# A change to a kernel

A Trainium2 kernel in raw Bass. Each change is traced through the code before it is run; then its result is given, and at the end why.

## The inputs

The reference program's inputs, by name, type and shape:

~~~text
x: float32 [16, 256, 512]
ctx_1024: float32 [16, 256, 256]
fside_BxSx2_0: float32 [16, 256, 2]
g_xattn: float32 [1]
g_ffn: float32 [1]
L0_xattn_Wq: float32 [512, 512]
L0_xattn_Wkv: float32 [256, 1024]
L0_xattn_Wout: float32 [512, 512]
L0_xattn_bout: float32 [512]
L0_ffn_gate_w: float32 [512, 8]
L0_ffn_up_w: float32 [512, 2048]
L0_ffn_down_w: float32 [2048, 512]
L0_ffn_expert_weight: float32 [512, 512]
L0_ffn_ln_gamma: float32 [512]
L0_ffn_ln_beta: float32 [512]
~~~

## The kernel

This version passes the check below. Parts that the changes do not touch are left out, as marked.

~~~python
from contextlib import ExitStack
import numpy as np
import concourse.bass as bass
from concourse import mybir
from concourse.alu_op_type import AluOpType as ALU
F32 = mybir.dt.float32
F32R = mybir.dt.float32r
ACT = mybir.ActivationFunctionType
AX = mybir.AxisListType
P = 128
B, S, D = 16, 256, 512
CD = 256
NH, HD = 32, 16
INTER, NEXP = 2048, 8
EPS = 1e-5
ROPE_BASE = 10000.0
POS = 2
HALF = HD // POS // 2
ANG = POS * HALF
TT = S // P
KC = D // P
CC = CD // P
NT = B * TT
STEPS = NH // 2
GROUPS = NH // 4
SCALE = 1.0 / float(np.sqrt(HD))
MC = INTER // P
BLK = 512
NB = B * S // BLK
UT = BLK // P
INC = 16
Q_PARTS = (0, 1, 0)
K_PARTS = (0, 0, 1)
ROWS_A = 3 * HD
ROWS_B = ROWS_A + 2
STACK_DMAS = 2 * len(Q_PARTS) * 2
PASSES = ((0, 0), (1, 0), (0, 1))
PREP_JOBS = ("K0", "X0", "Q0", "kT0", "qT0", "X1", "Q1", "K1", "qT1", "kT1")
PREP_SPLITS = tuple(job for job in PREP_JOBS if job[0] == "X" or job[1] == "T")
ROPES = tuple(job for job in PREP_JOBS if job[0] in "QK")
MID_JOBS = ("m0", "V0", "V1", "m1")
V_DONE = MID_JOBS.index("V1") + 1
POOL_ORDER = (0, "K0", "Q0", 1, "Q1", "K1")
TAIL_JOBS = ("a00", "a10", "a01", "a11", "aT0", "O0", "aT1", "O1")
LN_AT = (0, 5)
LATE = (0, 0, 0, 0, 0, 0, 0, 0, 0, 0, 0, 0, 0, 0, 0, 0)
SLOTS = {
    (0, 1): ["p:K0"], (1, 0): ["t:a01"], (1, 1): ["p:X0"], (2, 0): ["t:a11"], (2, 1): ["p:Q0<"],
    (3, 0): ["n:m1"], (3, 1): ["p:Q0"], (4, 0): ["t:aT0"], (4, 1): ["p:kT0"], (5, 0): ["p:qT0"],
    (5, 1): ["t:O0<"], (6, 0): ["p:X1"], (6, 1): ["t:O0"], (7, 1): ["p:Q1<"], (8, 0): ["t:aT1"],
    (8, 1): ["p:Q1"], (9, 0): ["m:m0"], (9, 1): ["p:K1"], (10, 0): ["p:qT1"], (10, 1): ["t:O1<"],
    (11, 0): ["p:kT1"], (11, 1): ["t:O1"], (12, 1): ["m:V0"], (13, 0): ["h:a00"], (13, 1): ["m:V1"],
    (14, 0): ["h:a10"],
}
def jobs_of(kinds):
    return [(x[0], x[2:]) for at in sorted(SLOTS) for x in SLOTS[at] if x[0] in kinds and x[-1] != "<"]
assert [x for _, x in jobs_of("p")] == list(PREP_JOBS)
assert jobs_of("th") == [("t", x) for x in TAIL_JOBS[2:]] + [("h", x) for x in TAIL_JOBS[:2]]
assert jobs_of("mn") == [("n", MID_JOBS[-1])] + [("m", x) for x in MID_JOBS[:-1]]
CUT = [x[2:-1] for items in SLOTS.values() for x in items if x[-1] == "<"]
def some(count):
    return not isinstance(count, int) or count > 0
def within(b):
    return not isinstance(b, int) or 0 <= b < B
def flamingo_gated(nc, x, ctxT, posT, g_x, g_f, wq, wkv, wout, bout, gate, up, down, wexp, gamma, beta, out):
    xt_d = x.rearrange("b (t p) d -> (b t) p d", p=P)
    out_d = out.rearrange("b (t p) d -> (b t) p d", p=P)
    ctx_d = ctxT.rearrange("b (c p) s -> b p c s", p=P)
    qk_d = [[[nc.dram_tensor(f"{x}T_{'hl'[part]}_{par}", [D, S], F32, kind="Internal").ap() for part in range(2)]
             for x in "qk"] for par in range(2)]
    x1_d = nc.dram_tensor("x1_scratch", [NT, P, D], F32, kind="Internal").ap()
    with ExitStack() as stack:
        def sem(name):
            return stack.enter_context(nc.semaphore(name))
        def bank(name, shape):
            return stack.enter_context(nc.psum_tensor(name, shape, F32))
        pA = bank("pA", [P, 2, 512])
        pB = bank("pB", [P, 2, 512])
        pO = bank("pO", [P, 512])
        pP = bank("pP", [P, 512])
        pM = bank("pM", [P, 512])
        pT = bank("pT", [P, 512])
        acc = [pA[:, 0, :], pA[:, 1, :], pB[:, 0, :], pB[:, 1, :]]
        pU = [pO[:, :], pP[:, :]]
        pE = pM[:, :]
        pX = pT[:, :]
        def keep(name, shape, dt=F32):
            return stack.enter_context(nc.sbuf_tensor(name, shape, dt))
        ident = keep("ident", [P, P])
        g_att = keep("g_att", [P, 1])
        g_ffn = keep("g_ffn", [P, 1])
        neg_half = keep("neg_half", [P, 1])
        stats = keep("stats", [P, 6])
        meanvar = keep("meanvar", [P, 2])
        var_eps = keep("var_eps", [P, 1])
        rstd = keep("rstd", [P, 1])
        first = ExitStack()
        def sb1(name, shape, dt=F32):
            return first.enter_context(nc.sbuf_tensor(name, shape, dt))
        wq_s = [sb1(f"wq{i}", [P, KC, D], F32R) for i in range(2)]
        wk_s = [sb1(f"wk{i}", [P, CC, D], F32R) for i in range(2)]
        wv_s = [sb1(f"wv{i}", [P, CC, D], F32R) for i in range(2)]
        wo_s = [sb1(f"wo{i}", [P, KC, D], F32R) for i in range(2)]
        st_q = [sb1(f"stq{i}", [P, STEPS, S], F32R) for i in range(2)]
        st_k = [sb1(f"stk{i}", [P, STEPS, S], F32R) for i in range(2)]
        qT = [sb1(f"qT{i}", [P, KC, S], F32R) for i in range(2)]
        kT = [sb1(f"kT{i}", [P, KC, S], F32R) for i in range(2)]
        probs = sb1("probs", [P, 4, 2, TT, S])
        v_s = [sb1(f"v{i}", [P, TT, NH, HD + 1]) for i in range(2)]
        ctx_raw = sb1("ctx_raw", [P, CC, S])
        ctx_s = [[sb1(f"ctx{i}{j}", [P, CC, S], F32R) for j in range(2)] for i in range(2)]
        xin = [sb1(f"xin{i}", [P, D]) for i in range(2)]
        xn = sb1("xn", [P, D])
        xnT = [sb1(f"xnT{i}", [P, KC, P], F32R) for i in range(2)]
        rot = {"Q": sb1("rot_q", [P, D]), "K": sb1("rot_k", [P, D])}
# ... lines 116 to 134 left out
        def sb2(name, shape, dt=F32):
            return second.enter_context(nc.sbuf_tensor(name, shape, dt))
        up_s = [sb2(f"up{i}", [P, KC, INTER], F32R) for i in range(2)]
        dn_s = [sb2(f"dn{i}", [P, MC, D], F32R) for i in range(2)]
        ex_s = [sb2(f"ex{i}", [P, KC, D], F32R) for i in range(2)]
        gt_s = [sb2(f"gt{i}", [P, KC, NEXP], F32R) for i in range(2)]
        gt_raw = sb2("gt_raw", [P, KC, NEXP])
        fT = [[sb2(f"fT{i}{j}", [P, KC, BLK], F32R) for j in range(2)] for i in range(2)]
        relu = [sb2(f"relu{i}", [P, BLK]) for i in range(2)]
        hid = [[sb2(f"hid{i}{j}", [P, BLK], F32R) for j in range(2)] for i in range(2)]
        fx = sb2("fx", [P, D])
        fres = sb2("fres", [P, D])
        y_s = sb2("y_s", [P, UT, D])
        g_gamma = sb2("g_gamma", [P, D])
        g_beta = sb2("g_beta", [P, D])
        gl = sb2("gl", [NEXP, BLK])
        glT = sb2("glT", [P, UT, NEXP])
        top = sb2("top", [P, UT, 8])
        route = [sb2(f"route{i}", [P, UT]) for i in range(2)]
        second.close()
        ident_made = sem("ident_made")
        consts_made = sem("consts_made")
        k_ones = sem("k_ones")
        o_zeroed = sem("o_zeroed")
        passed = sem("passed")
        small_in = sem("small_in")
        w_raw = [sem(f"w_raw{k}") for k in range(4)]
        w_hi = sem("w_hi")
        w_lo = sem("w_lo")
        gates_made = sem("gates_made")
        bias_made = sem("bias_made")
        setup = sem("setup")
        trig = sem("trig")
        tables = sem("tables")
        x_in = [sem(f"x_in{t}") for t in range(2)]
        ctx_in = sem("ctx_in")
        ctx_split = sem("ctx_split")
        st_made = sem("st_made")
        mv_made = sem("mv_made")
        ve_made = sem("ve_made")
        rstd_made = sem("rstd_made")
        xn_made = sem("xn_made")
        p_done = sem("p_done")
        p_taken = sem("p_taken")
        p_hi = sem("p_hi")
        roped = sem("roped")
        turned_out = sem("turned_out")
        st_in = [sem(f"st_in{h}") for h in range(2)]
        a_done = sem("a_done")
        max_done = sem("max_done")
        m_done = sem("m_done")
        m_taken = sem("m_taken")
        m_hi = sem("m_hi")
        m_in = sem("m_in")
        b_done = sem("b_done")
        exp_done = sem("exp_done")
        av_done = sem("av_done")
        av_taken = sem("av_taken")
        t_done = sem("t_done")
        t_taken = sem("t_taken")
        t_hi = sem("t_hi")
        rd_made = sem("rd_made")
        res_in = [sem(f"res_in{t}") for t in range(2)]
        res_made = sem("res_made")
        x1_made = sem("x1_made")
        x1_out = [sem(f"x1_out{t}") for t in range(2)]
        f_small = sem("f_small")
        gb_made = sem("gb_made")
        gt_hi = sem("gt_hi")
        gt_lo = sem("gt_lo")
        fx_in = sem("fx_in")
        fxn_made = sem("fxn_made")
        x_done = sem("x_done")
        x_taken = sem("x_taken")
        x_hi = sem("x_hi")
        top_made = sem("top_made")
        route_made = sem("route_made")
        u_done = sem("u_done")
        relu_made = sem("relu_made")
        hid_hi = sem("hid_hi")
        sq_made = sem("sq_made")
        hid_lo = sem("hid_lo")
        d_done = sem("d_done")
        e_done = sem("e_done")
        e_taken = sem("e_taken")
        y_made = sem("y_made")
        z_made = sem("z_made")
        fres_in = sem("fres_in")
        fin = sem("fin")
        out_made = sem("out_made")
        out_out = [sem(f"out_out{u}") for u in range(UT)]
        chunks = []
# ... lines 227 to 232 left out
        for c in range(KC):
            chunks.append((wout[c * P:(c + 1) * P, :], wo_s, c))
        W1 = len(chunks)
        up_d = up.rearrange("(c p) n -> p c n", p=P)
        ffn_chunks = []
        for m in range(MC):
            ffn_chunks += [("up", m), ("dn", m)]
            if m >= 7 and m < 7 + KC:
                ffn_chunks.append(("ex", m - 7))
        chunk_no = {key: W1 + k for k, key in enumerate(ffn_chunks)}
        w_early = ffn_chunks[:5]
        def w_at(m):
            return ffn_chunks[5 + 3 * m:5 + 3 * (m + 1)]
        def ffn_chunk(key):
            kind, m = key
            if kind == "up":
                return up_d[:, :, m * P:(m + 1) * P], [w[:, :, m * P:(m + 1) * P] for w in up_s]
            if kind == "dn":
                return down[m * P:(m + 1) * P, :], [w[:, m, :] for w in dn_s]
            return wexp[m * P:(m + 1) * P, :], [w[:, m, :] for w in ex_s]
        def raw2(k, key):
            r = y_s[:, k % 4, :]
            return r.rearrange("p (c n) -> p c n", c=KC) if key[0] == "up" else r
        def alone(eng):
            eng.sem_inc(passed, 1)
        block = stack.enter_context(nc.Block())
        def phase1(eng, iteration, ahead=0):
            for i in range(-2, 2):
                iteration(i, i)
            with eng.Fori(0, (B - 4) // 2 - ahead) as trip:
                iteration(2 * trip + 2, 0)
                iteration(2 * trip + 3, 1)
            for i in range(B - 2 - 2 * ahead, B + 1):
                iteration(i, i)
        @block.sync
        def _(sp):
            sp.dma_start(g_att[:], g_x.partition_broadcast(P)).then_inc(small_in, INC)
            sp.dma_start(g_ffn[:], g_f.partition_broadcast(P)).then_inc(small_in, INC)
            sp.dma_start(gbout[:], bout.partition_broadcast(P)).then_inc(small_in, INC)
            sp.dma_start(pos_s, posT).then_inc(small_in, INC)
            for k, (src, _, _) in enumerate(chunks):
                if k >= 4:
                    sp.wait_ge(w_lo, k - 3)
                sp.dma_start(raw1[k % 4], src).then_inc(w_raw[k % 4], INC)
            def load_x(b):
                for t in range(TT):
                    n = b * TT + t
                    if some(n - 1):
                        sp.wait_ge(xn_made, n - 1)
                    alone(sp)
                    sp.dma_start(xin[t][:], xt_d[n]).then_inc(x_in[t], INC)
                if some(b):
                    sp.wait_ge(ctx_split, 2 * b)
                alone(sp)
                sp.dma_start(ctx_raw[:], ctx_d[b]).then_inc(ctx_in, INC)
            def store_turned(b, par):
                sp.wait_ge(p_taken, len(PREP_JOBS) * (b + 1))
                alone(sp)
                if some(b - 1):
                    for half in range(2):
                        sp.wait_ge(st_in[half], INC * STACK_DMAS * (b - 1))
                        alone(sp)
                for dst, src in zip(qk_d[par], (qT, kT)):
                    for part in range(2):
                        sp.dma_start(dst[part].rearrange("(c p) s -> p c s", p=P),
                                     src[part][:].bitcast(F32)).then_inc(turned_out, INC)
            def load_stacks(b, par, half):
                sp.wait_ge(turned_out, 4 * INC * (b + 1))
                alone(sp)
                if some((b - 2) * STEPS + 8 * (half + 1)):
                    sp.wait_ge(b_done, (b - 2) * STEPS + 8 * (half + 1))
                for dst, src, parts in ((st_q[par], qk_d[par][0], Q_PARTS), (st_k[par], qk_d[par][1], K_PARTS)):
                    for r, part in enumerate(parts):
                        heads = src[part].rearrange("(l q d) s -> q d l s", q=2, d=HD)
                        for q in range(2):
                            row = 64 * q + HD * r
                            sp.dma_start(dst[row:row + HD, 8 * half:8 * half + 8, :].bitcast(F32),
                                         heads[q, :, 8 * half:8 * half + 8, :]).then_inc(st_in[half], INC)
            def load_max(b, par, half):
                sp.wait_ge(m_taken, len(MID_JOBS) * b + MID_JOBS.index(f"m{half}") + 1)
                for part in range(2):
                    for q in range(2):
                        row = 64 * q + ROWS_A + part
                        sp.dma_start(st_q[par][row:row + 1, 8 * half:8 * half + 8, :].bitcast(F32),
                                     mT[part][q:NH // 2:2, :].bitcast(F32)).then_inc(m_in, INC)
            def iteration(i, par):
                b2, b1, bt = i + 2, i + 1, i - 1
                def store_x1(t):
                    n = bt * TT + t
                    sp.wait_ge(x1_made, n + 1)
                    alone(sp)
                    sp.dma_start(x1_d[n], xres[t][:]).then_inc(x1_out[t], INC)
                if within(b1):
                    load_stacks(b1, (par + 1) % 2, 1)
                if within(i):
                    load_max(i, par % 2, 1)
                if within(bt):
                    for t in range(TT):
                        n = bt * TT + t
                        if some(bt):
                            sp.wait_ge(x1_out[t], INC * bt)
                        alone(sp)
                        sp.dma_start(xres[t][:], xt_d[n]).then_inc(res_in[t], INC)
                    store_x1(0)
                if within(b1):
                    load_max(b1, (par + 1) % 2, 0)
                if within(i + 3):
                    load_x(i + 3)
                if within(b2):
                    store_turned(b2, par % 2)
                    load_stacks(b2, par % 2, 0)
                if within(bt):
                    store_x1(1)
            load_x(0)
            sp.wait_ge(k_ones, 1)
            phase1(sp, iteration, ahead=1)
            for t in range(TT):
                sp.wait_ge(x1_out[t], INC * B)
            sp.dma_start(g_gamma[:], gamma.partition_broadcast(P)).then_inc(f_small, INC)
            sp.dma_start(g_beta[:], beta.partition_broadcast(P)).then_inc(f_small, INC)
            sp.dma_start(gt_raw[:], gate.rearrange("(c p) e -> p c e", p=P)).then_inc(f_small, INC)
            def load_fx(n):
                if some(n):
                    sp.wait_ge(x_done, x_job(n - 1) + 1)
                alone(sp)
                sp.dma_start(fx[:], x1_d[n]).then_inc(fx_in, INC)
            def x_job(n):
                return (UT + 2) * (n // UT) + n % UT
            def load_w(key):
                k = chunk_no[key]
                sp.wait_ge(w_lo, k - 3)
                sp.dma_start(raw2(k, key), ffn_chunk(key)[0]).then_inc(w_raw[k % 4], INC)
# ... lines 365 to 368 left out
            def next_fx(j, u):
                sp.wait_ge(x_done, (UT + 2) * (j + 1) + u if u else (UT + 2) * j + UT)
                alone(sp)
                sp.dma_start(fx[:], x1_d[(j + 1) * UT + u]).then_inc(fx_in, INC)
            def fblock(j, first_block=False, last=False):
                if not first_block:
                    for u in range(UT):
                        n = (j - 1) * UT + u
                        sp.dma_start(fres[:], x1_d[n]).then_inc(fres_in, INC)
                        sp.wait_ge(out_made, n + 1)
                        alone(sp)
                        sp.dma_start(out_d[n], y_s[:, u, :]).then_inc(out_out[u], INC)
                if first_block:
                    for m in range(MC):
                        if m + 2 in X_AT:
                            next_fx(j, X_AT.index(m + 2))
                        for key in w_at(m):
                            load_w(key)
# ... lines 387 to 398 left out
        def _(pool):
            nc.gpsimd.memset(ident[:], 0.0).then_inc(ident_made, 1)
            nc.gpsimd.memset(neg_half[:], -0.5)
            for i in range(2):
                last = nc.gpsimd.memset(v_s[i][:, :, :, HD:HD + 1], 1.0)
            last.then_inc(consts_made, 1)
            pool.wait_ge(ident_made, 1)
            nc.gpsimd.affine_select(out=ident[:], in_=ident[:], compare_op=ALU.not_equal, fill=1.0, base=0,
                                    pattern=[[-1, P]], channel_multiplier=1).then_inc(ident_made, 1)
            def inv_std(count):
                pool.wait_ge(mv_made, count)
                if some(count - 1):
                    pool.wait_ge(rstd_made, count - 1)
                alone(pool)
                nc.gpsimd.tensor_scalar_add(var_eps[:], meanvar[:, 1:2], EPS).then_inc(ve_made, 1)
                pool.wait_ge(ve_made, count)
                nc.gpsimd.tensor_tensor(rstd[:], var_eps[:], neg_half[:], ALU.pow).then_inc(rstd_made, 1)
            def rope_sum(b, name):
                r = ROPES.index(name)
                pool.wait_ge(p_taken, len(PREP_JOBS) * b + PREP_JOBS.index(name) + 1)
                t1 = rot[name[0]]
                nc.gpsimd.tensor_tensor(t1[:], t1[:], rot2[:], ALU.add).then_inc(roped, 1)
            def split_ctx(b, par):
                pool.wait_ge(ctx_in, INC * (b + 1))
                hi, lo = ctx_s[par]
                if some(b - 1):
                    pool.wait_ge(m_done, len(MID_JOBS) * (b - 2) + V_DONE)
                alone(pool)
                nc.gpsimd.tensor_copy(hi[:], ctx_raw[:]).then_inc(ctx_split, 1)
                pool.wait_ge(ctx_split, 2 * b + 1)
                nc.gpsimd.tensor_tensor(lo[:], ctx_raw[:], hi[:].bitcast(F32), ALU.subtract).then_inc(ctx_split, 1)
# ... lines 430 to 447 left out
            def ffn_inv_std(count):
                inv_std(NT + count)
            def finish_y(j, u, count):
                n = j * UT + u
                ffn_inv_std(count)
                y = y_s[:, u, :]
                pool.wait_ge(z_made, n + 1)
                nc.gpsimd.tensor_tensor(y, y, g_gamma[:], ALU.mult).then_inc(fin, 1)
                pool.wait_ge(fres_in, INC * (n + 1))
                nc.gpsimd.tensor_tensor(fres[:], fres[:], g_beta[:], ALU.add).then_inc(fin, 1)
                pool.wait_ge(fin, 2 * n + 2)
                nc.gpsimd.tensor_tensor(y, y, fres[:], ALU.add).then_inc(out_made, 1)
            for u in range(UT):
                ffn_inv_std(u + 1)
            pool.wait_ge(gb_made, 2)
            def fblock(j, first_block=False, last=False):
                done = 2 * UT * j
                if not first_block:
                    for u in range(UT):
                        finish_y(j - 1, u, done + u + 1)
                if not last:
                    for u in range(UT):
                        ffn_inv_std(done + UT + u + 1)
            fblock(0, first_block=True)
            with pool.Fori(0, (NB - 2) // 2) as trip:
                fblock(2 * trip + 1)
                fblock(2 * trip + 2)
            fblock(NB - 1, last=True)
            for u in range(UT):
                finish_y(NB - 1, u, 2 * UT * NB - UT + u + 1)
        @block.scalar
        def _(act):
            act.wait_ge(setup, 8)
            nc.scalar.activation(sin_a, ang.rearrange("p n a j -> p n (a j)"), ACT.Sin).then_inc(trig, 1)
            nc.scalar.activation(cos_a, turns.rearrange("p n a j -> p n (a j)"), ACT.Sin).then_inc(trig, 1)
            act.wait_ge(small_in, INC * 4)
            nc.scalar.activation(g_att[:], g_att[:], ACT.Tanh).then_inc(gates_made, 1)
            nc.scalar.activation(g_ffn[:], g_ffn[:], ACT.Tanh).then_inc(gates_made, 1)
            for k, (_, dst, c) in enumerate(chunks):
                act.wait_ge(w_raw[k % 4], INC * (k // 4 + 1))
                nc.scalar.copy(dst[0][:, c, :], raw1[k % 4]).then_inc(w_hi, 1)
            def job(kind, name, i, par):
                if kind == "p":
                    b, par = i + 2, par % 2
                    if not within(b) or name not in PREP_SPLITS:
                        return
                    act.wait_ge(p_done, len(PREP_JOBS) * b + PREP_JOBS.index(name) + 1)
                    psum = pP[:, :].rearrange("p (c s) -> p c s", c=KC)
                    t = int(name[-1])
                    if name[0] == "X":
                        nc.scalar.copy(xnT[0][:], psum).then_inc(p_hi, 1)
                        return
                    if some(b):
                        act.wait_ge(turned_out, 4 * INC * b)
                    if name[0] == "q":
                        nc.scalar.mul(qT[0][:, :, t * P:(t + 1) * P], psum, SCALE).then_inc(p_hi, 1)
                    else:
                        nc.scalar.copy(kT[0][:, :, t * P:(t + 1) * P], psum).then_inc(p_hi, 1)
                elif kind in "mn":
                    b = i + 1 if kind == "m" else i
                    par = (par + 1) % 2 if kind == "m" else par % 2
                    if not within(b):
                        return
                    act.wait_ge(m_done, len(MID_JOBS) * b + MID_JOBS.index(name) + 1)
                    k = int(name[-1])
                    if name[0] == "V":
                        if some(b - 1):
                            act.wait_ge(av_done, GROUPS * (b - 1))
                        nc.scalar.copy(v_s[par][:, k, :, 0:HD],
                                       pM[:, :].rearrange("p (h e) -> p h e", h=NH)).then_inc(m_taken, 1)
                    else:
                        if some(2 * b + k):
                            act.wait_ge(m_in, 4 * INC * (2 * b + k))
                        nc.scalar.copy(mT[0][:], pM[0:NH // 2, 0:S]).then_inc(m_hi, 1)
                else:
                    b = i - 1 if kind == "t" else i
                    if not within(b) or name[:2] != "aT":
                        return
                    act.wait_ge(t_done, len(TAIL_JOBS) * b + TAIL_JOBS.index(name) + 1)
                    nc.scalar.copy(aT[0][:], pT[:, :].rearrange("p (c s) -> p c s", c=KC)).then_inc(t_hi, 1)
            def take_av(b, g):
                act.wait_ge(av_done, GROUPS * b + g + 1)
                need = len(TAIL_JOBS) * (b - 1) + (2 if g < GROUPS // 2 else 4)
                if some(need):
                    act.wait_ge(t_done, need)
                nc.scalar.copy(av_s[:, g, :], pO[:, 0:S]).then_inc(av_taken, 1)
            def iteration(i, par):
                for s in range(STEPS):
                    for item in SLOTS.get((s, 0), []):
                        if item[-1] != "<":
                            job(item[0], item[2:], i, par)
                    if within(i):
                        if s >= 2 and s % 2 == 0:
                            take_av(i, s // 2 - 1)
                        act.wait_ge(b_done, STEPS * i + s + 1)
                        if some(GROUPS * i + s // 2 - 1):
                            act.wait_ge(av_done, GROUPS * i + s // 2 - 1)
                        nc.scalar.activation(probs[:, s % 4, :, :, :].rearrange("p a b s -> p a (b s)"),
                                             pB[:, :, :], ACT.Exp).then_inc(exp_done, 1)
# ... lines 547 to 549 left out
                if within(i):
                    take_av(i, GROUPS - 1)
            phase1(act, iteration)
            for t in range(TT):
                act.wait_ge(x1_out[t], INC * B)
            act.wait_ge(f_small, 3 * INC)
            nc.scalar.copy(gt_s[0][:], gt_raw[:]).then_inc(gt_hi, 1)
            def split(key):
                k = chunk_no[key]
                act.wait_ge(w_raw[k % 4], INC * (k // 4 + 1))
                nc.scalar.copy(ffn_chunk(key)[1][0], raw2(k, key)).then_inc(w_hi, 1)
            def turned(j, par, u):
                act.wait_ge(x_done, (UT + 2) * j + u + 1)
                nc.scalar.copy(fT[par][0][:, :, u * P:(u + 1) * P],
                               pX.rearrange("p (c s) -> p c s", c=KC)).then_inc(x_hi, 1)
            def fblock(j, par, first_block=False, last=False):
                for m in range(MC):
                    a = MC * j + m
                    act.wait_ge(u_done, a + 1)
                    if some(a - 1):
                        act.wait_ge(hid_lo, a - 1)
                    nc.scalar.activation(relu[m % 2][:], pU[m % 2], ACT.Relu).then_inc(relu_made, 1)
                    act.wait_ge(relu_made, a + 1)
                    if some(a - 1):
                        act.wait_ge(d_done, a - 1)
                    nc.scalar.activation(hid[m % 2][0][:], relu[m % 2][:], ACT.Square).then_inc(hid_hi, 1)
                    if m == 1:
                        act.wait_ge(x_done, (UT + 2) * j + UT + 1)
                        nc.scalar.copy(gl[:], pX[0:NEXP, :]).then_inc(x_taken, 1)
                    if not last and m in X_AT:
                        turned(j + 1, (par + 1) % 2, X_AT.index(m))
                    if m in E_AT:
                        u = E_AT.index(m)
                        expert_out(j, par, u)
                    if first_block:
                        for key in w_at(m):
                            split(key)
            def expert_out(j, par, u):
                act.wait_ge(e_done, UT * j + u + 1)
                act.wait_ge(route_made, j + 1)
                if isinstance(j, int) and j == 0:
                    act.wait_ge(w_lo, W1 + len(ffn_chunks))
                else:
                    act.wait_ge(out_out[u], INC * j)
                nc.scalar.activation(y_s[:, u, :], pE, ACT.Copy,
                                     scale=route[par % 2][:, u:u + 1]).then_inc(e_taken, 1)
# ... lines 596 to 599 left out
            fblock(0, 0, first_block=True)
            with act.Fori(0, (NB - 2) // 2) as trip:
                fblock(2 * trip + 1, 1)
                fblock(2 * trip + 2, 0)
            fblock(NB - 1, 1, last=True)
        @block.tensor
        def _(pe):
# ... lines 607 to 609 left out
            pe.wait_ge(w_lo, W1)
            def product(dst, lhs, rhs, chunks_, half=None):
                low = chunks_ // 2 if half == 1 else 0
                high = chunks_ // 2 if half == 0 else chunks_
                for c in range(low, high):
                    for a, w in PASSES:
                        last = nc.tensor.matmul(dst, lhs(a, c), rhs(w, c), start=(c == 0 and (a, w) == PASSES[0]),
                                                stop=(c == chunks_ - 1 and (a, w) == PASSES[-1]))
                return last
            def turn(dst, src):
                for c in range(KC):
                    last = nc.tensor.transpose(dst[:, c * P:(c + 1) * P], src(c), ident[:])
                return last
            def job(kind, name, i, par):
                name, half = (name[:-1], 0) if name[-1] == "<" else (name, 1 if name in CUT else None)
                if kind == "p":
                    b, par = i + 2, par % 2
                    if not within(b):
                        return
                    pos = PREP_JOBS.index(name)
                    if half != 1 and some(len(PREP_JOBS) * b + pos):
                        pe.wait_ge(p_taken, len(PREP_JOBS) * b + pos)
                    t = int(name[-1])
                    if name[0] == "X":
                        pe.wait_ge(xn_made, TT * b + t + 1)
                        last = turn(pP, lambda c: xn[:, c * P:(c + 1) * P])
                    elif name[0] == "Q":
                        last = product(pP[:, :], lambda a, c: xnT[a][:, c, :], lambda w, c: wq_s[w][:, c, :], KC,
                                       half)
                    elif name[0] == "K":
                        pe.wait_ge(ctx_split, 2 * b + 2)
                        last = product(pP[:, :], lambda a, c: ctx_s[par][a][:, c, t * P:(t + 1) * P],
                                       lambda w, c: wk_s[w][:, c, :], CC)
                    else:
                        src = rot[name[0].upper()]
                        pe.wait_ge(roped, len(ROPES) * b + ROPES.index(name[0].upper() + name[-1]) + 1)
                        last = turn(pP, lambda c: src[:, c * P:(c + 1) * P])
                    if half != 0:
                        last.then_inc(p_done, 1)
                elif kind in "mn":
                    b = i + 1 if kind == "m" else i
                    par = (par + 1) % 2 if kind == "m" else par % 2
                    if not within(b):
                        return
                    pos = MID_JOBS.index(name)
                    k = int(name[-1])
                    if some(len(MID_JOBS) * b + pos):
                        pe.wait_ge(m_taken, len(MID_JOBS) * b + pos)
                    if name[0] == "V":
                        last = product(pM[:, :], lambda a, c: ctx_s[par][a][:, c, k * P:(k + 1) * P],
# ... lines 660 to 666 left out
                else:
                    b = i - 1 if kind == "t" else i
                    if not within(b):
                        return
                    pos = TAIL_JOBS.index(name)
                    if half != 1 and some(len(TAIL_JOBS) * b + pos):
                        pe.wait_ge(t_taken, len(TAIL_JOBS) * b + pos)
                    if name[:2] == "aT":
                        last = turn(pT, lambda c: attn[int(name[-1])][:, c * P:(c + 1) * P])
                    elif name[0] == "O":
                        last = product(pT[:, :], lambda a, c: aT[a][:, c, :], lambda w, c: wo_s[w][:, c, :], KC,
                                       half)
                    else:
                        t, heads = int(name[1]), int(name[2])
                        pe.wait_ge(av_taken, GROUPS * b + GROUPS // 2 * (heads + 1))
                        last = turn(pT, lambda c: av_s[:, GROUPS // 2 * heads + c, t * P:(t + 1) * P])
                    if half != 0:
                        last.then_inc(t_done, 1)
            def logits_a(b, par, s):
                if s % 8 == 0:
                    pe.wait_ge(st_in[s // 8], INC * STACK_DMAS * (b + 1))
                if some(STEPS * b + s):
                    pe.wait_ge(max_done, STEPS * b + s)
                for t in range(TT):
                    for q in range(2):
                        rows = slice(64 * q, 64 * q + ROWS_A)
                        last = nc.tensor.matmul(pA[:, q, t * S:(t + 1) * S], st_q[par][rows, s, t * P:(t + 1) * P],
                                                st_k[par][rows, s, :], start=True, stop=True)
                last.then_inc(a_done, 1)
            def logits_b(b, par, s):
                if s % 8 == 0:
                    pe.wait_ge(m_in, 4 * INC * (2 * b + s // 8 + 1))
                if some(STEPS * b + s):
                    pe.wait_ge(exp_done, STEPS * b + s)
                for t in range(TT):
                    for q in range(2):
                        rows = slice(64 * q, 64 * q + ROWS_B)
                        last = nc.tensor.matmul(pB[:, q, t * S:(t + 1) * S], st_k[par][rows, s, t * P:(t + 1) * P],
                                                st_q[par][rows, s, :], start=True, stop=True)
                last.then_inc(b_done, 1)
            def times_v(b, par, g):
                pe.wait_ge(exp_done, STEPS * b + 2 * g + 2)
                if g == 0:
                    pe.wait_ge(m_taken, len(MID_JOBS) * b + V_DONE)
                if some(GROUPS * b + g):
                    pe.wait_ge(av_taken, GROUPS * b + g)
                for t in range(TT):
                    for j in range(4):
                        last = nc.tensor.matmul(pO[32 * j:32 * j + HD + 1, 0:S], v_s[par][:, t, 4 * g + j, :],
                                                probs[:, (2 * g + j // 2) % 4, j % 2, t, :],
                                                start=(t == 0), stop=(t == TT - 1))
                last.then_inc(av_done, 1)
# ... lines 719 to 733 left out
            def turned(j, u):
                n = UT * j + u
                pe.wait_ge(fxn_made, n + 1)
                if some((UT + 2) * j + u):
                    pe.wait_ge(x_taken, (UT + 2) * j + u)
                turn(pX, lambda c: fx[:, c * P:(c + 1) * P]).then_inc(x_done, 1)
            def routing(j, par):
                pe.wait_ge(x_taken, (UT + 2) * j + UT)
                product(pX[0:NEXP, :], lambda a, c: gt_s[a][:, c, :], lambda w, c: fT[par][w][:, c, :],
                        KC).then_inc(x_done, 1)
            def routing_turned(j):
                pe.wait_ge(x_taken, (UT + 2) * j + UT + 1)
                alone(pe)
                for u in range(UT):
                    last = nc.tensor.transpose(pX[:, u * NEXP:(u + 1) * NEXP], gl[:, u * P:(u + 1) * P],
                                               ident[0:NEXP, 0:NEXP])
                last.then_inc(x_done, 1)
            def hidden(j, par, m, first_block):
                a = MC * j + m
                if some(a - 1):
                    pe.wait_ge(relu_made, a - 1)
                if m == 0:
                    pe.wait_ge(x_taken, (UT + 2) * j + UT)
                if first_block:
                    pe.wait_ge(w_lo, chunk_no["up", m] + 1)
                product(pU[m % 2], lambda x_, c: up_s[x_][:, c, m * P:(m + 1) * P],
                        lambda w, c: fT[par][w][:, c, :], KC).then_inc(u_done, 1)
            def shared(j, m, first_block):
                a = MC * j + m
                pe.wait_ge(hid_lo, a + 1)
                if m == 0 and some(UT * j):
                    pe.wait_ge(y_made, UT * j)
                if first_block:
                    pe.wait_ge(w_lo, chunk_no["dn", m] + 1)
                for u in range(UT):
                    for k, (x_, w) in enumerate(PASSES):
                        last = nc.tensor.matmul(acc[u], hid[m % 2][x_][:, u * P:(u + 1) * P], dn_s[w][:, m, :],
                                                start=(m == 0 and k == 0), stop=(m == MC - 1 and k == 2))
                last.then_inc(d_done, 1)
            def expert(j, par, u, first_block):
                if first_block:
                    pe.wait_ge(w_lo, chunk_no["ex", KC - 1] + 1)
                if some(UT * j + u):
                    pe.wait_ge(e_taken, UT * j + u)
                product(pE, lambda a, c: fT[par][a][:, c, u * P:(u + 1) * P], lambda w, c: ex_s[w][:, c, :],
                        KC).then_inc(e_done, 1)
            def fblock(j, par, first_block=False, last=False):
                for m in range(MC):
# ... lines 782 to 788 left out
                    if not last and m in X_AT:
                        turned(j + 1, X_AT.index(m))
                    if m in E_AT:
                        expert(j, par, E_AT.index(m), first_block)
                shared(j, MC - 1, first_block)
            for u in range(UT):
# ... lines 795 to 802 left out
        def _(dve):
            nc.vector.memset(pO[:, :], 0.0).then_inc(o_zeroed, 1)
            for i in range(2):
                for r in (32, 96):
                    last = nc.vector.memset(st_k[i][r:r + 32, :, :].bitcast(F32), 1.0)
            last.then_inc(k_ones, 1)
            dve.wait_ge(small_in, INC * 4)
# ... lines 810 to 819 left out
            nc.vector.tensor_scalar(turns, turns, -round_to, None, ALU.add).then_inc(setup, 1)
            for k, part in enumerate((hi_pi, two_pi - hi_pi)):
                dve.wait_ge(setup, 3 + k)
                nc.vector.scalar_tensor_tensor(ang, turns, -part, ang, ALU.mult, ALU.add).then_inc(setup, 1)
            dve.wait_ge(setup, 5)
            pi = float(np.float32(3.1415925))
# ... lines 826 to 836 left out
            nc.vector.tensor_scalar(gbout[:], gbout[:], g_att[:, 0:1], None, ALU.mult).then_inc(bias_made, 1)
            for k, (_, dst, c) in enumerate(chunks):
                dve.wait_ge(w_hi, k + 1)
                nc.vector.tensor_tensor(dst[1][:, c, :], raw1[k % 4], dst[0][:, c, :].bitcast(F32),
                                        ALU.subtract).then_inc(w_lo, 1)
            dve.wait_ge(tables, 1)
            def mean_var(src, count):
                if some(count - 1):
                    dve.wait_ge(mv_made, count - 1)
                nc.vector.bn_stats(stats[:], src).then_inc(st_made, 1)
                dve.wait_ge(st_made, count)
                if some(count - 1):
                    dve.wait_ge(rstd_made, count - 1)
                alone(dve)
                nc.vector.bn_aggr(meanvar[:], stats[:]).then_inc(mv_made, 1)
            def normalise(dst, src, count):
                dve.wait_ge(rstd_made, count)
                return nc.vector.tensor_scalar(dst, src, meanvar[:, 0:1], rstd[:, 0:1], ALU.subtract, ALU.mult)
            def job(kind, name, i, par):
                if kind == "p":
                    b = i + 2
                    if not within(b):
                        return
                    pos = PREP_JOBS.index(name)
                    t = int(name[-1])
                    if name in PREP_SPLITS:
                        dve.wait_ge(p_hi, len(PREP_SPLITS) * b + PREP_SPLITS.index(name) + 1)
                        psum = pP[:, :].rearrange("p (c s) -> p c s", c=KC)
                        if name[0] == "X":
                            op = nc.vector.tensor_tensor(xnT[1][:], psum, xnT[0][:].bitcast(F32), ALU.subtract)
                        else:
                            src, scale = (qT, SCALE) if name[0] == "q" else (kT, 1.0)
                            cut = slice(t * P, (t + 1) * P)
                            op = nc.vector.scalar_tensor_tensor(src[1][:, :, cut], psum, scale,
                                                                src[0][:, :, cut].bitcast(F32),
                                                                ALU.mult, ALU.subtract)
                        op.then_inc(p_taken, 1)
                        return
                    dve.wait_ge(p_done, len(PREP_JOBS) * b + pos + 1)
                    n = TT * b + t
                    xv = pP[:, :].rearrange("p (h k two) -> p h k two", h=NH, two=2)
                    r = ROPES.index(name)
                    def table(a):
                        return a[:, bass.ds(n, 1), :, :].to_broadcast([P, NH, ANG, 2])
                    def view(a):
                        return a[:].rearrange("p (h k two) -> p h k two", h=NH, two=2)
                    nc.vector.tensor_tensor(view(rot[name[0]]), xv, table(cos_t), ALU.mult)
                    if some(len(ROPES) * b + r):
                        dve.wait_ge(roped, len(ROPES) * b + r)
                    nc.vector.tensor_tensor(view(rot2), xv[:, :, :, ::-1], table(sin_t), ALU.mult).then_inc(p_taken, 1)
                elif kind in "mn":
                    b = i + 1 if kind == "m" else i
# ... lines 889 to 893 left out
                else:
# ... lines 895 to 899 left out
                    if name[:2] == "aT":
# ... lines 901 to 903 left out
                        return
                    dve.wait_ge(t_done, len(TAIL_JOBS) * b + pos + 1)
                    if name[0] == "O":
                        n = TT * b + t
# ... lines 908 to 915 left out
                    c = 4 * b + pos
                    nc.vector.reciprocal(rden[:], heads[:, :, HD]).then_inc(rd_made, 1)
                    dve.wait_ge(rd_made, c + 1)
                    nc.vector.tensor_tensor(
# ... lines 920 to 956 left out
            def split(key):
                k = chunk_no[key]
                dve.wait_ge(w_hi, k + 1)
                hi, lo = ffn_chunk(key)[1]
                nc.vector.tensor_tensor(lo, raw2(k, key), hi.bitcast(F32), ALU.subtract).then_inc(w_lo, 1)
            def norm_in(n, count):
                dve.wait_ge(fx_in, INC * (n + 1))
                mean_var(fx[:], NT + count)
                normalise(fx[:], fx[:], NT + count).then_inc(fxn_made, 1)
            def turned(j, par, u):
                dve.wait_ge(x_hi, UT * j + u + 1)
                cut = slice(u * P, (u + 1) * P)
                nc.vector.tensor_tensor(fT[par][1][:, :, cut], pX.rearrange("p (c s) -> p c s", c=KC),
                                        fT[par][0][:, :, cut].bitcast(F32), ALU.subtract).then_inc(x_taken, 1)
            def sum_y(j):
                for u in range(UT):
                    if u == 0:
                        dve.wait_ge(d_done, MC * (j + 1))
                    dve.wait_ge(e_taken, UT * j + u + 1)
                    nc.vector.tensor_tensor(y_s[:, u, :], acc[u], y_s[:, u, :], ALU.add).then_inc(y_made, 1)
            def norm_y(j, u, count):
                n = UT * j + u
                dve.wait_ge(y_made, n + 1)
                mean_var(y_s[:, u, :], NT + count)
                normalise(y_s[:, u, :], y_s[:, u, :], NT + count).then_inc(z_made, 1)
# ... lines 982 to 1028 left out
X_AT = (5, 7, 9, 11)
E_AT = (12, 13, 14, 15)
def kernel(**inputs):
# ... lines 1032 to 1054 left out
    args = [nc.dram_tensor(k, v.shape, mybir.dt.from_np(v.dtype), kind="ExternalInput").ap()
            for k, v in arrays.items()]
    out = nc.dram_tensor("out", (B, S, D), F32, kind="ExternalOutput").ap()
# ... lines 1058 to 1061 left out
~~~

## The check

Each version is built for the chip and then run in the instruction-level simulator with its race detector on. The run must end, and the outputs must be finite and agree with the reference within bounds. A version can fail by a data race, a semaphore race, a deadlock, NaN or inf, wrong values, a read of memory that it has not written, or a refusal by the build. The simulator fills memory that was never written with NaN and refuses most reads of bytes that still belong to an earlier tile. The race detector takes semaphore waits and drains, with what follows from them, as order. Queue order serves between TensorE's matmuls and transposes, except in the row-tile case below; on another engine it does not order a compute instruction's write after an earlier compute instruction's read, whatever the distance. It also counts as data races, when nothing orders them, two engines on one PSUM bank and 32-partition quadrant, reads included; two matmuls from different row tiles of one tiling mode into one bank and quadrant; and two Pool instructions in which different Q7 cores both read or both write the same 16 partitions, the cores being counted from each operand's start partition. A wait on an engine's compute instruction covers its earlier compute instructions. Most reads of SBUF or PSUM bytes last written under another tensor's name are refused, padding included.

## Change 1, to the kernel above

~~~diff
--- before.py
+++ after.py
@@ -66,8 +66,8 @@
     xt_d = x.rearrange("b (t p) d -> (b t) p d", p=P)
     out_d = out.rearrange("b (t p) d -> (b t) p d", p=P)
     ctx_d = ctxT.rearrange("b (c p) s -> b p c s", p=P)
-    qk_d = [[[nc.dram_tensor(f"{x}T_{'hl'[part]}_{par}", [D, S], F32, kind="Internal").ap() for part in range(2)]
-             for x in "qk"] for par in range(2)]
+    qk_d = [[nc.dram_tensor(f"{x}T_scratch{par}", [2, D, S], F32, kind="Internal").ap() for x in "qk"]
+            for par in range(2)]
     x1_d = nc.dram_tensor("x1_scratch", [NT, P, D], F32, kind="Internal").ap()
     with ExitStack() as stack:
         def sem(name):
@@ -286,28 +286,31 @@
                 alone(sp)
                 sp.dma_start(ctx_raw[:], ctx_d[b]).then_inc(ctx_in, INC)
             def store_turned(b, par):
-                sp.wait_ge(p_taken, len(PREP_JOBS) * (b + 1))
-                alone(sp)
                 if some(b - 1):
                     for half in range(2):
                         sp.wait_ge(st_in[half], INC * STACK_DMAS * (b - 1))
                         alone(sp)
-                for dst, src in zip(qk_d[par], (qT, kT)):
+                for dst, src, last_job in zip(qk_d[par], (qT, kT), ("qT1", "kT1")):
+                    sp.wait_ge(p_taken, len(PREP_JOBS) * b + PREP_JOBS.index(last_job) + 1)
+                    alone(sp)
                     for part in range(2):
                         sp.dma_start(dst[part].rearrange("(c p) s -> p c s", p=P),
                                      src[part][:].bitcast(F32)).then_inc(turned_out, INC)
             def load_stacks(b, par, half):
-                sp.wait_ge(turned_out, 4 * INC * (b + 1))
-                alone(sp)
                 if some((b - 2) * STEPS + 8 * (half + 1)):
                     sp.wait_ge(b_done, (b - 2) * STEPS + 8 * (half + 1))
-                for dst, src, parts in ((st_q[par], qk_d[par][0], Q_PARTS), (st_k[par], qk_d[par][1], K_PARTS)):
+                    alone(sp)
+                slots = slice(8 * half, 8 * half + 8)
+                for k, (dst, src, parts) in enumerate(((st_q[par], qk_d[par][0], Q_PARTS),
+                                                        (st_k[par], qk_d[par][1], K_PARTS))):
+                    sp.wait_ge(turned_out, 4 * INC * b + 2 * INC * (k + 1))
+                    alone(sp)
                     for r, part in enumerate(parts):
                         heads = src[part].rearrange("(l q d) s -> q d l s", q=2, d=HD)
                         for q in range(2):
                             row = 64 * q + HD * r
-                            sp.dma_start(dst[row:row + HD, 8 * half:8 * half + 8, :].bitcast(F32),
-                                         heads[q, :, 8 * half:8 * half + 8, :]).then_inc(st_in[half], INC)
+                            sp.dma_start(dst[row:row + HD, slots, :].bitcast(F32),
+                                         heads[q, :, slots, :]).then_inc(st_in[half], INC)
             def load_max(b, par, half):
                 sp.wait_ge(m_taken, len(MID_JOBS) * b + MID_JOBS.index(f"m{half}") + 1)
                 for part in range(2):
~~~

### Trace

1. The diff, hunk by hunk.
- Hunk 1: the eight DRAM scratches [D, S] become four of [2, D, S], named `qT_scratch0`, `kT_scratch0`, `qT_scratch1` and `kT_scratch1`. `qk_d[par][0][part]` still indexes a [512, 256] view.
- Hunk 2, `store_turned`: the `st_in` waits now come first. The single `p_taken` wait is split, with one for `qT1` before the two qT stores and one for `kT1` before the two kT stores. All four stores still add 16 each to `turned_out`.
- Hunk 2, `load_stacks`: the `b_done` wait comes first. The `turned_out` wait is split: `4*INC*b + 2*INC*(k+1)` for k = 0 (six st_q loads) and k = 1 (six st_k loads). `slots` names the old slice.

2. Shapes and names. `dst[part].rearrange("(c p) s -> p c s", p=P)` gives [128, 4, 256], matching qT's [P, KC, S]. `(l q d) s` with q=2, d=16 gives l=16, so `heads[q, :, slots, :]` is [16, 8, 256], matching `dst[row:row+16, slots, :]`. Rows are 0..47 and 64..111 as before. The four tensor names are distinct, and each part is a disjoint half of its tensor. The layout holds.

3. Are qT and kT complete when stored? `PREP_JOBS.index("qT1")` is 8, so the first wait is `p_taken >= 10b+9`; `kT1` has index 9, so the second is 10b+10. For b=0 these are 9 and 10, for b=7 79 and 80, for b=15 159 and 160. qT0 and qT1 are positions 4 and 8, both inside the first count. Their lo halves increment `p_taken` on Vector, after its wait on `p_hi` for Scalar's hi copy. Both parts of qT are therefore covered at 10b+9, and both parts of kT at 10b+10. The source reads are ordered.

4. Can a store overwrite scratch still being read? Block b uses the scratch of b-2. The wait `st_in[half] >= 192*(b-1)` still precedes both store pairs; for b=2 it is 192 on each half. Could block b-1's loads, already in flight, fill that count? Half 1 of b-1 is issued only after `b_done >= 16*(b-2)`. The PE passed its own `st_in` waits for the older stacks in `logits_a`, whose exact place relative to this point is in left-out PE lines. This wait and those loads' guards keep the values that they had, so the hunk only reorders sequencer waits here.

5. Does the early `st_in` wait create a cycle? It needs loads of block b-2, issued by SP in earlier iterations, and nothing from block b. The `b_done` wait in `load_stacks(b, par, 0)` is 16(b-2)+8, unchanged in value and still ahead of all twelve loads. No new cyclic demand appears.

6. WAR on qT and kT by the next block: Scalar waits `turned_out >= 64*b` before writing block b. That is the total of all stores of blocks 0..b-1, so no later DMA can contribute: stores of block b need `p_taken` at 10b+9, which follows those Scalar writes. This wait stays unambiguous.

7. The split wait itself. At b=0, SP issues Q-hi and Q-lo, waits for `p_taken >= 10`, then issues K-hi and K-lo. Next, `load_stacks(0, 0, 0)` with k=0 waits for `turned_out >= 32`. Which increments can meet 32? Four DMAs are in flight, together bringing 64. Q-hi + Q-lo makes 32, but so does K-hi + K-lo, or any mix of individual engine completions from all four. The Trainium skill's DMA page says that completion is not FIFO per issuing engine, and that two DMAs in flight sharing one semaphore let a later one's early completions fill the earlier one's count.

8. Does anything complete the Q stores before the K stores are issued? Between them stand `sp.wait_ge(p_taken, ... "kT1" ...)` and `alone(sp)`. The kT1 job depends on p_done, `p_hi` and Scalar's `turned_out >= 64*b`. At b=0 that last wait is skipped by `some(b)`, and at b=7 it is 448, which only the older blocks' stores fill. No printed producer on that path waits for 64b+32. `alone(sp)` increments `passed` and waits for no DMA. Thus the ambiguity remains: at b=7 the wait is 480 while increments up to 512 are in flight; at b=15 it is 992 against 1024.

9. Consequence for data: the st_q loads read `qT_scratch{par}` after only that wait. If K completions fill it, the loads read scratch that the Q stores have not finished writing, a DRAM RAW without order. Both defects come from the same wait. The earlier version asked for 64(b+1), the full total.

10. The k=1 wait is `4*INC*b + 4*INC` = 64(b+1), the full sum of everything issued, so the st_k loads are well ordered. `load_stacks(b1, ..., 1)` runs one iteration later, after SP has already passed 64(b+1); its k=0 wait at 64b+32 is ambiguous as a number but harmless for data. Half 0, k=0 is the exposed place.

11. Weighing. Shapes, names, source readiness and progress hold. The fault is the wait `turned_out >= 64b+32`, reachable in the very first `store_turned`/`load_stacks` pair (b=0) on every schedule, since both K stores are issued before it. It is a wait that different increments can meet, which is the semaphore race; the unordered read of the Q scratch is its data side and ranks second. The forecast is a semaphore race on `turned_out`, with a data race on `qT_scratch0` as the alternative report.

Verdict before the run: it fails with a semaphore race (chance of passing: 6 in 100).

### Result

The version failed with a semaphore race.

~~~text
SemaphoreRace: SP (I-101) waits for semaphore $130 turned_out >= 32, which can be met by SP (I-94) (incremented it to 16), SP (I-95) (incremented it to 32) and also by SP (I-98) (incremented it to 48), SP (I-99) (incremented it to 64): on hardware the wait may pass after either.
~~~

## Trying a fix

Steps 7 and 9 found it: at b = 0 the wait (I-101) needs 32, which the Q stores I-94 and I-95 or the K stores I-98 and I-99 can supply. Each pair needs its own semaphore, Scalar's waits included, so K stores need not wait for Q.

~~~diff
--- before.py
+++ after.py
@@ -179,5 +179,5 @@
         p_hi = sem("p_hi")
         roped = sem("roped")
-        turned_out = sem("turned_out")
+        turned_out = [sem(f"turned_out{k}") for k in range(2)]
         st_in = [sem(f"st_in{h}") for h in range(2)]
         a_done = sem("a_done")
@@ -291,10 +291,10 @@
                         sp.wait_ge(st_in[half], INC * STACK_DMAS * (b - 1))
                         alone(sp)
-                for dst, src, last_job in zip(qk_d[par], (qT, kT), ("qT1", "kT1")):
+                for done, dst, src, last_job in zip(turned_out, qk_d[par], (qT, kT), ("qT1", "kT1")):
                     sp.wait_ge(p_taken, len(PREP_JOBS) * b + PREP_JOBS.index(last_job) + 1)
                     alone(sp)
                     for part in range(2):
                         sp.dma_start(dst[part].rearrange("(c p) s -> p c s", p=P),
-                                     src[part][:].bitcast(F32)).then_inc(turned_out, INC)
+                                     src[part][:].bitcast(F32)).then_inc(done, INC)
             def load_stacks(b, par, half):
                 if some((b - 2) * STEPS + 8 * (half + 1)):
@@ -304,5 +304,5 @@
                 for k, (dst, src, parts) in enumerate(((st_q[par], qk_d[par][0], Q_PARTS),
                                                         (st_k[par], qk_d[par][1], K_PARTS))):
-                    sp.wait_ge(turned_out, 4 * INC * b + 2 * INC * (k + 1))
+                    sp.wait_ge(turned_out[k], 2 * INC * (b + 1))
                     alone(sp)
                     for r, part in enumerate(parts):
@@ -502,5 +502,5 @@
                         return
                     if some(b):
-                        act.wait_ge(turned_out, 4 * INC * b)
+                        act.wait_ge(turned_out[0 if name[0] == "q" else 1], 2 * INC * b)
                     if name[0] == "q":
                         nc.scalar.mul(qT[0][:, :, t * P:(t + 1) * P], psum, SCALE).then_inc(p_hi, 1)
~~~

Each wait now asks for everything issued on its semaphore: 32(b+1) at the loads and 32b at Scalar. Block b's Q or K stores start only after Scalar has passed its corresponding waits, through p_taken, so no later increment can stand in. The risks are one more semaphore, a use of turned_out in a left-out line, and the earlier st_in wait, whose order rests partly on left-out PE lines. These look small. Chance of passing: 89 in 100.

The patched version passed the check.

The pass confirms that one semaphore per name removes the race: the st_q loads wait for both qT stores, and the st_k loads for both kT stores. This cures the fault, adds no wait and keeps the split and the early `st_in` wait. Its price is one more semaphore. The fault was only in the half 0 wait before the st_q loads; the half 1 loads and Scalar's waits were safe and change only to follow the new semaphores. The unseen lines proved no obstacle in the check; the patched version was not run on a chip.

## Why change 1 failed

The deciding rule is the message's: a wait must not be open to different increments that nothing orders. The Trainium skill's DMA page supports it: completion is not FIFO per issuing engine, and DMAs in flight on a shared semaphore can fill each other's count.

Before the change, `load_stacks` waited for `4 * INC * (b + 1)`, the total of everything issued, so no other DMA could stand in.

A chip would be harmed too (not run): the loads could read `qT_scratch0` before the qT stores have landed, by the same page.

The trace in hindsight. Step 7 decided it, with step 8 showing that nothing completes the Q stores before the K stores are issued.

Step 6 is false in "which follows those Scalar writes": block b's Q stores are released at `p_taken` 10b+9, the same count that releases the PE's kT1 job, so they can add while Scalar waits for 64b before kT1. This is harmless, since Scalar passed 64b before kT0, when only the older blocks' stores could have filled it.

Step 10 is false in "ambiguous as a number": SP had passed 64(b+1), so nothing was in flight there.

Step 4 is false in saying that "those loads' guards keep the values that they had": the `b_done` guard does, but for block b-1 the `turned_out` guard of the st_q loads falls from 64b to 64b-32. Step 4 also rested partly on left-out PE lines. The result settles the wait at 32; the data race ranked second was not reported, and the patched version orders that read.

To carry over. When a wait for a total over several DMAs is split into partial counts on the same semaphore, list every DMA that can add to it by the time of the wait. If their sum exceeds the awaited value, they are not all known to be complete, and the uncounted ones are ordered neither after the wait nor after the counted increments, the uncounted ones can fill it. The cures are a semaphore for each group, a wait for the full total, or a wait for the first group before the next is issued.
